# Moving the MLP output projection and the final layer norm later in each pipeline step, with the projection in another PSUM bank

A Trainium2 kernel in raw Bass, reviewed for correctness before it was run.

## The reference

~~~python
import numpy as np
import jax
import jax.numpy as jnp
def _softmax(x, axis=-1):
    return jax.nn.softmax(x, axis=axis)
def _gelu(x):
    return jax.nn.gelu(x, approximate=True)
def _silu(x):
    return jax.nn.silu(x)
def _sigmoid(x):
    return jax.nn.sigmoid(x)
def _layernorm(x, axis=-1, eps=1e-05):
    m = jnp.mean(x, axis=axis, keepdims=True)
    v = jnp.var(x, axis=axis, keepdims=True)
    return (x - m) / jnp.sqrt(v + eps)
def _scatter_add(tgt, idx, src, axis=0):
    return tgt.at[idx].add(src)
def _segment_sum(src, seg, n):
    return jax.ops.segment_sum(src, seg, n)
kernel_name = 'mk_gnn_resnorm_d1_gnn_r8_327bd9'
def setup_inputs(seed: int=0):
    np.random.seed(seed)
    _w = jnp.asarray
    def _rec_inputs():
        import jax
        import jax.numpy as jnp
        _gk = jax.random.key(seed)
        x = -0.000202 + 1 * jax.random.normal(jax.random.fold_in(_gk, 1), (12500, 128), jnp.float32)
        src = jax.random.randint(jax.random.fold_in(_gk, 2), (200000,), 0, 12500, jnp.int32)
        dst = jax.random.randint(jax.random.fold_in(_gk, 3), (200000,), 0, 12500, jnp.int32)
        _o = jnp.argsort(dst, stable=True)
        src = src[_o]
        dst = dst[_o]
        edge_attr_128 = -5.16925e-05 + 1.00005 * jax.random.normal(jax.random.fold_in(_gk, 11), (200000, 128), jnp.float32)
        return (x, src, dst, edge_attr_128)
    x, src, dst, edge_attr_128 = _rec_inputs()
    def _L0_gnn_setup():
        import jax, jax.numpy as jnp
        import numpy as np
        N, E, D, H = (6250, 100000, 128, 8)
        C = D // H
        NEG_SLOPE = 0.2
        EPS = 1e-05
        def _layer_norm(x, w):
            mu = x.mean(-1, keepdims=True)
            var = ((x - mu) ** 2).mean(-1, keepdims=True)
            return (x - mu) / jnp.sqrt(var + EPS) * w
        key = jax.random.key(seed)
        ks = jax.random.split(key, 9)
        s = 0.05
        return {'x': jax.random.normal(ks[0], (N, D), dtype=jnp.float32), 'edge_index': jax.random.randint(ks[1], (2, E), 0, N, dtype=jnp.int32), 'edge_attr': jax.random.normal(ks[2], (E, D), dtype=jnp.float32), 'ln1_w': jnp.ones((D,), jnp.float32), 'lin_l_w': jax.random.normal(ks[3], (D, D), dtype=jnp.float32) * s, 'lin_l_b': jnp.zeros((D,), jnp.float32), 'lin_r_w': jax.random.normal(ks[4], (D, D), dtype=jnp.float32) * s, 'lin_r_b': jnp.zeros((D,), jnp.float32), 'lin_edge_w': jax.random.normal(ks[5], (D, D), dtype=jnp.float32) * s, 'att': jax.random.normal(ks[6], (H, C), dtype=jnp.float32) * s, 'attn_bias': jnp.zeros((D,), jnp.float32), 'ln2_w': jnp.ones((D,), jnp.float32), 'fc_w': jax.random.normal(ks[7], (4 * D, D), dtype=jnp.float32) * s, 'proj_w': jax.random.normal(ks[8], (D, 4 * D), dtype=jnp.float32) * s}
    _L0_gnn_all = _L0_gnn_setup()
    _L0_gnn_in = {k: v for k, v in _L0_gnn_all.items() if k in ('ln1_w', 'lin_l_w', 'lin_l_b', 'lin_r_w', 'lin_r_b', 'lin_edge_w', 'att', 'attn_bias', 'ln2_w', 'fc_w', 'proj_w')}
    del _L0_gnn_all
    return {'x': x, 'src': src, 'dst': dst, 'edge_attr_128': edge_attr_128, 'L0_gnn_ln1_w': _L0_gnn_in['ln1_w'], 'L0_gnn_lin_l_w': _L0_gnn_in['lin_l_w'], 'L0_gnn_lin_l_b': _L0_gnn_in['lin_l_b'], 'L0_gnn_lin_r_w': _L0_gnn_in['lin_r_w'], 'L0_gnn_lin_r_b': _L0_gnn_in['lin_r_b'], 'L0_gnn_lin_edge_w': _L0_gnn_in['lin_edge_w'], 'L0_gnn_att': _L0_gnn_in['att'], 'L0_gnn_attn_bias': _L0_gnn_in['attn_bias'], 'L0_gnn_ln2_w': _L0_gnn_in['ln2_w'], 'L0_gnn_fc_w': _L0_gnn_in['fc_w'], 'L0_gnn_proj_w': _L0_gnn_in['proj_w']}
def reference(x, src, dst, edge_attr_128, L0_gnn_ln1_w, L0_gnn_lin_l_w, L0_gnn_lin_l_b, L0_gnn_lin_r_w, L0_gnn_lin_r_b, L0_gnn_lin_edge_w, L0_gnn_att, L0_gnn_attn_bias, L0_gnn_ln2_w, L0_gnn_fc_w, L0_gnn_proj_w):
    import jax
    import jax.numpy as jnp
    def _L0_gnn_ref(x, edge_index, edge_attr, ln1_w, lin_l_w, lin_l_b, lin_r_w, lin_r_b, lin_edge_w, att, attn_bias, ln2_w, fc_w, proj_w):
        import jax, jax.numpy as jnp
        import numpy as np
        N, E, D, H = (6250, 100000, 128, 8)
        C = D // H
        NEG_SLOPE = 0.2
        EPS = 1e-05
        def _layer_norm(x, w):
            mu = x.mean(-1, keepdims=True)
            var = ((x - mu) ** 2).mean(-1, keepdims=True)
            return (x - mu) / jnp.sqrt(var + EPS) * w
        n, d = x.shape
        h_heads, c = att.shape
        h = _layer_norm(x, ln1_w)
        xl = (h @ lin_l_w.T + lin_l_b).reshape(n, h_heads, c)
        xr = (h @ lin_r_w.T + lin_r_b).reshape(n, h_heads, c)
        e = (edge_attr @ lin_edge_w.T).reshape(-1, h_heads, c)
        src, dst = (edge_index[0], edge_index[1])
        z = jax.nn.leaky_relu(xl[src] + xr[dst] + e, NEG_SLOPE)
        logits = jnp.einsum('ehc,hc->eh', z, att)
        m = jax.lax.stop_gradient(jax.ops.segment_max(logits, dst, num_segments=n))
        num = jnp.exp(logits - m[dst])
        den = jax.ops.segment_sum(num, dst, num_segments=n)
        alpha = num / den[dst]
        msg = xl[src] * alpha[..., None]
        attn_out = jax.ops.segment_sum(msg, dst, num_segments=n).reshape(n, d) + attn_bias
        x = x + attn_out
        h2 = _layer_norm(x, ln2_w)
        x = x + jax.nn.relu(h2 @ fc_w.T) @ proj_w.T
        return x
    edge_index = jnp.stack([src, dst])
    x = _layernorm(x + _L0_gnn_ref(x, edge_index, edge_attr_128, L0_gnn_ln1_w, L0_gnn_lin_l_w, L0_gnn_lin_l_b, L0_gnn_lin_r_w, L0_gnn_lin_r_b, L0_gnn_lin_edge_w, L0_gnn_att, L0_gnn_attn_bias, L0_gnn_ln2_w, L0_gnn_fc_w, L0_gnn_proj_w), axis=-1)
    return x
_drawn_inputs = setup_inputs
def setup_inputs(seed=0):
    import zlib
    import numpy as np
    out = dict(_drawn_inputs(seed))
    spreads = {'L0_gnn_ln1_w': (1.0, 0.6),
     'L0_gnn_lin_l_b': (0.0, 0.1),
     'L0_gnn_lin_r_b': (0.0, 2.0),
     'L0_gnn_attn_bias': (0.0, 0.1),
     'L0_gnn_ln2_w': (1.0, 0.2)}
    factors = {'edge_attr_128': 8.0, 'L0_gnn_lin_r_w': 8.0, 'L0_gnn_lin_edge_w': 8.0, 'L0_gnn_att': 5.197}
    for name, (base, spread) in spreads.items():
        noise = np.random.default_rng([zlib.crc32(name.encode()), seed]).standard_normal(out[name].shape)
        drawn = base * np.exp(spread * noise) if base else spread * noise
        out[name] = jnp.asarray(drawn.astype(out[name].dtype))
    for name, factor in factors.items():
        out[name] = (out[name] * factor).astype(out[name].dtype)
    return out
~~~

## The kernel before

This version passed the check below.

Parts that the change does not touch are left out, as marked.

~~~python
from contextlib import ExitStack
import concourse.bass as bass
from concourse import mybir
P = 128
N, E, D, H = 12500, 200000, 128, 8
HC = D // H
CH = 14
EG = CH * P
G = -(-E // EG)
EP = G * EG
CW = CH + CH % 2
GROUPS = [(0, 4), (4, 4), (8, 3), (11, 3)]
SUMMED = (3,)
HALVES = [(0, 8), (8, CH - 8)]
UN = 4
NB = 3
UP = 3
BATCHES = 33
NP = BATCHES * NB * P
WT = 216
HID = 4 * D
MAX_ROUNDS = -(-(G + N // P) // UN)
MS = HC + 1
AW = H * MS
BIG = 1.0e30
EPS = 1e-05
SLOPE = 0.2
assert G <= P and G % UN == 0 and G // UN > 2 and NP >= N + P and MAX_ROUNDS * UN < WT
ALU = mybir.AluOpType
ACT = mybir.ActivationFunctionType
AX = mybir.AxisListType
# ... lines 32 to 34 left out
def gnn_kernel(nc, x, ea_t, edges, dst_row, bounds, ln1_w, wlr_t, blr, we_t, att, attn_bias,
               ln2_w, fc_t, proj_t, out):
    xl_tab = nc.dram_tensor("xl_tab", (NP, D), F32, kind="Internal").ap()
    xr_tab = nc.dram_tensor("xr_tab", (NP, 3, D), BF16, kind="Internal").ap()
    with ExitStack() as ctx:
        def sb(name, shape, dt=F32):
            return ctx.enter_context(nc.sbuf_tensor(name, shape, dt))
        def ps(name, shape, dt=F32):
            return ctx.enter_context(nc.psum_tensor(name, shape, dt))
        def sem(name):
            return ctx.enter_context(nc.semaphore(name))
        def sems(name, n):
            return [sem(f"{name}{k}") for k in range(n)]
        ident = sb("ident", [P, P])
# ... lines 49 to 111 left out
        msg = sb("msg", [P, CH * H, MS])
        accs = sb("accs", [P, 2, AW + H + 1])
        tmpa = sb("tmpa", [P, AW])
        sel = sb("sel", [P, 2, P])
        rden = sb("rden", [P, 2, H])
        attn = sb("attn", [P, D])
        xab = sb("xab", [P, D])
        x1 = sb("x1", [P, 2, D])
        y1 = sb("y1", [P, 2, D])
        st2 = sb("st2", [P, 2, 6])
        mv2 = sb("mv2", [P, 2, 2])
        ln_v = sb("ln_v", [P, 2])
        rs2 = sb("rs2", [P, 2])
        neg2 = sb("neg2", [P, 2])
        off2 = sb("off2", [P, 2])
        hn = sb("hn", [P, D])
        hnt = sb("hnt", [P, P])
        hid = sb("hid", [P, 4, P])
        ob = sb("ob", [P, 2, D])
        pz = ps("pz", [P, 2, 4, D])
        pmt = ps("pmt", [P, 2, 8 * P], BF16)
        pch = ps("pch", [P, 512])
        pag = ps("pag", [P, 512])
        pcy = ps("pcy", [P, 512])
        pnd = ps("pnd", [P, 512])
        ch_lt, ch_vt = pch[:, 0:P], pch[:, P:P + CH * H]
        ch_sh = pch[:, 0:CH * 2 * H].rearrange("p (c k) -> p c k", k=2 * H)
        ch_cand = pch[:, 240:240 + CH * (2 * H + 1)].rearrange("p (c k) -> p c k", k=2 * H + 1)
        carry, aggr = pcy[:, 0:AW + H + 1], pag[:, 0:AW]
        p_bank = (pch, pag, pcy)
        pz_rows = pz[:].rearrange("p b (t a) d -> p (b t) (a d)", a=2)
        w_loaded = sem("w_loaded")
        consts = sem("consts")
        scaled = sem("scaled")
        scaled_t = sem("table_steps")
        tables = sem("tables")
        tab_ps = sem("tab_ps")
        ptab = sem("ptab")
        px_loaded = sems("px_loaded", UP)
        p_stats = sem("p_stats")
        p_bn = sem("p_bn")
# ... lines 153 to 161 left out
        p_mid = sem("p_mid")
        p_low = sem("p_low")
        p_stored = sems("p_stored", UP)
        idx_loaded = sems("idx_loaded", UN)
        ea_loaded = sems("ea_loaded", 2)
        xw_loaded = sems("xw_loaded", UN)
        gathered = sems("gathered", UN)
        stored = sem("stored")
        pe_lt = sem("pe_lt"); pe_z = sem("pe_z"); pe_mt = sem("pe_mt"); pe_carry = sem("pe_carry")
        pe_vt = sem("pe_vt"); pe_sel = sem("pe_sel"); pe_sh = sem("pe_sh"); pe_ht = sem("pe_ht")
        pe_fc = sem("pe_fc"); pe_agg = sem("pe_agg"); pe_proj = sem("pe_proj")
        a_runf = sem("a_runf"); a_mt = sem("a_mt"); a_hi = sem("a_hi"); a_relu = sem("a_relu")
        a_ln = sem("a_ln"); a_rs = sem("a_rs"); a_m32 = sem("a_m32"); a_hnt = sem("a_hnt")
        a_hid = sem("a_hid"); a_fac = sem("a_fac"); a_exp = sem("a_exp")
        a_neg = sem("a_neg"); a_off = sem("a_off"); a_hn = sem("a_hn"); a_out = sem("a_out")
        v_dl = sem("v_dl"); v_last = sem("v_last"); v_diff = sem("v_diff"); v_m = sem("v_m")
        v_scan = sem("v_scan"); v_tmp = sem("v_tmp"); v_acc = sem("v_acc"); v_vlast = sem("v_vlast")
        v_low = sem("v_low"); v_leak = sem("v_leak"); v_att = sem("v_att"); v_lg = sem("v_lg")
        v_pen = sem("v_pen"); v_cand = sem("v_cand"); v_clow = sem("v_clow"); v_mblk = sem("v_mblk"); v_max = sem("v_max")
        v_farg = sem("v_farg"); v_mhi = sem("v_mhi"); v_mlo = sem("v_mlo"); v_dlt = sem("v_dlt"); v_dhi = sem("v_dhi")
        v_dmin = sem("v_dmin"); v_msg = sem("v_msg"); v_den = sem("v_den"); v_rden = sem("v_rden")
        v_attn = sem("v_attn"); v_xab = sem("v_xab"); v_x1 = sem("v_x1"); v_st = sem("v_st")
        v_mv = sem("v_mv"); v_y1 = sem("v_y1")
        v_y = sem("v_y"); v_sum = sem("v_sum"); v_stf = sem("v_stf"); v_mvf = sem("v_mvf")
        v_pen2 = sem("v_pen2"); v_sel = sem("v_sel")
        LOADS = 10
        PEEL = 2 * UN
# ... lines 189 to 217 left out
        sp_passed, pool_passed, dve_passed = sem("sp_passed"), sem("pool_passed"), sem("dve_passed")
        def alone(eng, passed):
            eng.sem_inc(passed, 1)
        block = ctx.enter_context(nc.Block())
        @block.sync
        def _(sp):
# ... lines 224 to 229 left out
            sp.dma_start(w_fc[:], fc_t).then_inc(w_loaded, 16)
            sp.dma_start(w_pr[:], proj_t).then_inc(w_loaded, 16)
            sp.dma_start(att_b[:], att.broadcast_to([P, D])).then_inc(w_loaded, 16)
            sp.dma_start(a_bias[:], attn_bias.broadcast_to([P, D])).then_inc(w_loaded, 16)
# ... lines 234 to 255 left out
            def step(w, j, r, lo, hi):
# ... lines 257 to 278 left out
                if lo <= 3 < hi:
                    s = (j - 3) % UN
                    if not (isinstance(w, int) and w < UN + 3):
                        sp.wait_ge(v_y1, done(w, UN + 3))
                        alone(sp, sp_passed)
                    base = sp.value_load(item_i[0:1, 1, bass.ds(w - 3, 1)], min_val=0, max_val=N)
                    sp.dma_start(xw[:, s], x[bass.ds(base, P), :]).then_inc(xw_loaded[s], 16)
                if lo <= 6 < hi:
                    base = sp.value_load(item_i[0:1, 1, bass.ds(w - 6, 1)], min_val=0, max_val=N)
                    sp.wait_ge(a_out, done(w, 6))
                    alone(sp, sp_passed)
                    if not (isinstance(w, int) and w == 6):
                        sp.wait_ge(stored, (w - 6) * 16)
                        alone(sp, sp_passed)
                    sp.dma_start(out[bass.ds(base, P), :], ob[:, (j - 6) % 2]).then_inc(stored, 16)
            n_items = items(sp, step, 7)
            sp.wait_ge(stored, n_items * 16)
            alone(sp, sp_passed)
        @block.gpsimd
# ... lines 298 to 332 left out
        def _(pe):
# ... lines 334 to 337 left out
            pe.matmul(pch[:, 0:WT], ones[:], tabs[:, 0, :], start=True, stop=True).then_inc(tab_ps, 1)
            pe.matmul(pag[:, 0:WT], ones[:], tabs[:, 1, :], start=True, stop=True).then_inc(tab_ps, 1)
            pe.matmul(pnd[:, 0:WT], ones[:], tabs[:, 2, :], start=True, stop=True).then_inc(tab_ps, 1)
            pe.wait_ge(ptab, 3)
            pe.matmul(pch[:, 0:1], ones[:], bnd_f[:, 0:1], start=True, stop=True).then_inc(tab_ps, 1)
            pe.wait_ge(scaled, 3)
            pe.wait_ge(tables, 1)
            def p_step(b, t, s, lo, hi):
                if lo <= 1 < hi:
# ... lines 347 to 350 left out
                    for n in range(NB):
                        ins = pe.transpose(p_bank[k][:, n * P:(n + 1) * P], phn[:, k, n], ident[:])
                    ins.then_inc(p_tr, 1)
                    pe.wait_ge(p_ht, b)
                    if not (isinstance(b, int) and b < 2):
                        pe.wait_ge(p_add, b - 1)
                    for n in range(NB):
                        ins = pe.matmul(pz_rows[:, n], pht[:, k, n * P:(n + 1) * P], w_lr[:],
                                        start=n % 2 == 0, stop=n % 2 == 1 or n == NB - 1)
                    ins.then_inc(p_mm, 1)
            batches(pe, p_step, 2)
            def z_start(w, j, q):
                c0, n = GROUPS[q]
                if isinstance(w, int) and w == 1 and q < 2:
                    pe.wait_ge(p_add, BATCHES)
                else:
                    pe.wait_ge(v_leak, group(w, q - 2))
                for k in range(n):
                    pe.matmul(pz[:, q % 2, k], ea[:, (j - 1) % 2, (c0 + k) * P:(c0 + k + 1) * P], w_e[:], start=k == 0, stop=False)
                    if q not in SUMMED:
                        pe.matmul(pz[:, q % 2, k], ident[:], gx[:, (j - 1) % UN, c0 + k], start=False, stop=False)
            def z_end(w, j, q):
                c0, n = GROUPS[q]
                for k in range(n):
                    for part in range(3):
                        ins = pe.matmul(pz[:, q % 2, k], mt[:, (j - 1) % UN, (c0 + k) * P:(c0 + k + 1) * P],
                                        xrw[:, (j - 1) % 2, part], start=False, stop=k == n - 1 and part == 2)
                ins.then_inc(pe_z, 1)
            def sums(u):
                for k in range(CH):
                    ins = pe.matmul(aggr, m32[:, u, k], msg[:, k * H:(k + 1) * H].rearrange("p a b -> p (a b)"),
                                    start=k == 0, stop=k == CH - 1)
                ins.then_inc(pe_agg, 1)
            def step(w, j, r, lo, hi):
                p, a, b, c, d = (lo <= k < hi for k in range(5))
                v, u = (j - 2) % 2, (j - 3) % 2
                if a:
                    pe.wait_ge(ea_loaded[(j - 1) % 2], in_slot(r, j, 1, 2, 32))
                    pe.wait_ge(gathered[(j - 1) % UN], in_slot(r, j, 1, UN, 16 * CH))
                    z_start(w, j, 0)
                    pe.wait_ge(a_mt, done(w, 1, 2, 2))
                    z_end(w, j, 0)
                if b:
                    pe.wait_ge(v_lg, done(w, 2, 2, 2))
                    pe.transpose(ch_lt[0:CH * H], lg[:, v, :], ident[:]).then_inc(pe_lt, 1)
                if d:
                    pe.wait_ge(a_hid, done(w, 4))
                    for k in range(4):
                        ins = pe.matmul(pnd[:, 0:D], hid[:, k], w_pr[:, k], start=k == 0, stop=k == 3)
                    ins.then_inc(pe_proj, 1)
                if a:
                    z_start(w, j, 1)
                    z_end(w, j, 1)
                if b:
                    pe.wait_ge(v_scan, done(w, 2))
                    pe.transpose(ch_vt, scan[0:CH * H, :], ident[0:CH * H, 0:CH * H]).then_inc(pe_vt, 1)
                if c:
                    pe.wait_ge(v_msg, done(w, 3))
                    pe.wait_ge(a_m32, done(w, 3))
                    sums(u)
                if a:
                    z_start(w, j, 2)
                    z_end(w, j, 2)
                if b:
                    pe.wait_ge(v_low, done(w, 2))
                    pe.wait_ge(a_hi, done(w, 2))
                    for k in range(CH):
                        ins = pe.matmul(ch_cand[:, k], m16[:, (j - 2) % UN, :, k], vs[:, (j - 2) % UN, k],
                                        start=True, stop=True, skip_group_check=True)
                    ins.then_inc(pe_sel, 1)
                if a:
                    z_start(w, j, 3)
                    z_end(w, j, 3)
                if b:
                    if c:
                        pe.wait_ge(v_acc, done(w, 3))
                        pe.wait_ge(v_sel, done(w, 3))
                    pe.matmul(carry, sel[:, u], accs[:, u], start=True, stop=True).then_inc(pe_carry, 1)
                if p:
                    pe.wait_ge(v_m, done(w, 0))
                    if not (isinstance(w, int) and w < 1):
                        pe.wait_ge(a_mt, done(w, 1, 2, 2))
                    for k in range(CH):
                        ins = pe.transpose(pmt[:, k // 8, (k % 8) * P:(k % 8 + 1) * P], m16[:, j, :, k], ident16[:])
                        if k in (7, CH - 1):
                            ins.then_inc(pe_mt, 1)
                if c:
                    pe.wait_ge(a_hn, done(w, 3))
                    pe.transpose(pnd[:, 0:P], hn[:], ident[:]).then_inc(pe_ht, 1)
                if b:
                    pe.wait_ge(v_mlo, done(w, 2))
                    for k in range(CH):
                        ins = pe.matmul(ch_sh[:, k], mt[:, (j - 2) % UN, k * P:(k + 1) * P], ms[:],
                                        start=True, stop=True, skip_group_check=True)
                    ins.then_inc(pe_sh, 1)
                if c:
                    pe.wait_ge(a_hnt, done(w, 3))
                    for k in range(4):
                        ins = pe.matmul(pnd[:, k * P:(k + 1) * P], w_fc[:, k * P:(k + 1) * P], hnt[:],
                                        start=k == 0, stop=k == 3)
                    ins.then_inc(pe_fc, 1)
            items(pe, step, 5)
        @block.scalar
        def _(act):
            nc.scalar.preload_act_table_set("natural_log_exp_and_others")
            act.wait_ge(tables, 1)
            def p_step(b, t, s, lo, hi):
                if lo <= 0 < hi:
                    act.wait_ge(p_stats, NB * b + NB)
                    if not (isinstance(b, int) and b < UP):
                        act.wait_ge(p_hn, b - (UP - 1))
                    nc.scalar.activation(plv[:, s], pmv[:, s, :, 1], ACT.Ln, bias=eps_t[:]).then_inc(p_ln, 1)
                    act.wait_ge(p_ln, b + 1)
                    nc.scalar.activation(prs[:, s], plv[:, s], ACT.Exp, scale=-0.5).then_inc(p_rstd, 1)
                if lo <= 1 < hi:
                    k = (s - 1) % UP
                    act.wait_ge(p_tr, b)
                    if not (isinstance(b, int) and b < UP + 1):
                        act.wait_ge(p_mm, b - UP)
                    nc.scalar.activation(pht[:, k], p_bank[k][:, 0:NB * P], ACT.Copy).then_inc(p_ht, 1)
                if lo <= 2 < hi:
                    k = (s - 2) % UP
                    act.wait_ge(p_add, b - 1)
                    if not (isinstance(b, int) and b < UP + 2):
                        act.wait_ge(p_stored[k], (t + (s - 2) // UP) * 32)
                    nc.scalar.activation(pxr[:, k, :, 0], pf[:, k, :, D:2 * D], ACT.Copy).then_inc(p_hi, 1)
                    act.wait_ge(p_res, b - 1)
                    nc.scalar.activation(pxr[:, k, :, 1], pres[:, k], ACT.Copy).then_inc(p_mid, 1)
            batches(act, p_step, 3)
            def relu(w, q):
                c0, n = GROUPS[q]
                if not (isinstance(w, int) and w < 2):
                    act.wait_ge(v_leak, group(w, q - 4))
                if q in SUMMED:
                    act.wait_ge(v_sum, done(w, 1, SUMMED.index(q) + 1, len(SUMMED)))
                else:
                    act.wait_ge(pe_z, group(w, q))
                nc.scalar.activation(zr[:, c0:c0 + n], zl[:, c0:c0 + n] if q in SUMMED else pz[:, q % 2, 0:n],
                                     ACT.Relu).then_inc(a_relu, 1)
            def normalise(k, ready, at, rows, to, signal):
                act.wait_ge(*ready)
                nc.scalar.activation(neg2[:, k:k + 1], mv2[:, k, 0:1], ACT.Copy, scale=-1.0).then_inc(a_neg, 1)
                nc.scalar.activation(ln_v[:, k:k + 1], mv2[:, k, 1:2], ACT.Ln, bias=eps_t[:]).then_inc(a_ln, 1)
                act.wait_ge(a_ln, at)
                nc.scalar.activation(rs2[:, k:k + 1], ln_v[:, k:k + 1], ACT.Exp, scale=-0.5).then_inc(a_rs, 1)
                act.wait_ge(a_neg, at)
                act.wait_ge(a_rs, at)
                nc.scalar.activation(off2[:, k:k + 1], neg2[:, k:k + 1], ACT.Identity, scale=rs2[:, k:k + 1]).then_inc(a_off, 1)
                act.wait_ge(a_off, at)
                nc.scalar.activation(to, rows, ACT.Identity, scale=rs2[:, k:k + 1], bias=off2[:, k:k + 1]).then_inc(signal, 1)
            def step(w, j, r, lo, hi):
                p, a, b, c, d = (lo <= k < hi for k in range(5))
                n, i, v, u, y = j % 2, (j - 1) % 2, (j - 2) % 2, (j - 3) % 2, (j - 4) % 2
                if a:
                    relu(w, 0)
                    relu(w, 1)
                if b:
                    act.wait_ge(v_vlast, done(w, 2))
                    nc.scalar.activation(vs[:, (j - 2) % UN, :, 0:H], vlast[:], ACT.Copy).then_inc(a_hi, 1)
                if d:
                    if not (isinstance(w, int) and w < 6):
                        act.wait_ge(stored, (w - 5) * 16)
                    normalise(1, (v_mvf, done(w, 4)), done(w, 4, 2, 2), y1[:, y], ob[:, y], a_out)
                if a:
                    act.wait_ge(v_m, done(w, 1))
                    if c:
                        act.wait_ge(pe_agg, done(w, 3))
                    nc.scalar.activation(m32[:, i], m16[:, (j - 1) % UN].rearrange("p n c -> p c n")[:, 0:CH], ACT.Copy).then_inc(a_m32, 1)
                    relu(w, 2)
                if p:
                    act.wait_ge(v_diff, done(w, 0))
                    nc.scalar.activation(runf[0:CH * H, n], runf[0:CH * H, n], ACT.Copy, scale=BIG).then_inc(a_runf, 1)
                if c:
                    normalise(0, (v_mv, done(w, 3)), done(w, 3, 1, 2), x1[:, u], hn[:], a_hn)
                if c:
                    act.wait_ge(pe_ht, done(w, 3))
                    nc.scalar.activation(hnt[:], pnd[:, 0:P], ACT.Copy).then_inc(a_hnt, 1)
                if a:
                    relu(w, 3)
                if b:
                    act.wait_ge(v_farg, done(w, 2))
                    nc.scalar.activation(fac[:, v], farg[:], ACT.Exp).then_inc(a_fac, 1)
                if p:
                    for k, (c0, m) in enumerate(HALVES):
                        act.wait_ge(pe_mt, w * 2 + (k + 1))
                        nc.scalar.activation(mt[:, j, c0 * P:(c0 + m) * P], pmt[:, k, 0:m * P],
                                             ACT.Copy).then_inc(a_mt, 1)
                if b:
                    act.wait_ge(v_dmin, done(w, 2))
                    if c:
                        act.wait_ge(pe_agg, done(w, 3))
                    nc.scalar.activation(msg[:, :, HC], dmin[:], ACT.Exp).then_inc(a_exp, 1)
                if c:
                    act.wait_ge(pe_fc, done(w, 3))
                    nc.scalar.activation(hid[:].rearrange("p a n -> p (a n)"), pnd[:], ACT.Relu).then_inc(a_hid, 1)
            items(act, step, 5)
        @block.vector
        def _(dve):
            V = nc.vector
            dve.wait_ge(w_loaded, 16 * LOADS)
            dve.wait_ge(consts, 6)
            t = [0]
            def link(ins):
                t[0] += 1
                ins.then_inc(scaled_t, 1)
                dve.wait_ge(scaled_t, t[0])
            link(V.tensor_tensor(bnd_d[:], bnd[:, 1:2], bnd[:, 0:1], ALU.subtract))
            link(V.tensor_scalar(bnd_d[:], bnd_d[:], 7, None, ALU.arith_shift_right))
            V.tensor_scalar(bnd_f[:, 0:1], bnd_d[:], 1.0, None, ALU.add).then_inc(ptab, 1)
            dve.wait_ge(tab_ps, 1)
            link(V.tensor_copy(bnd_f[:, 1:2], pch[:, 0:1]))
            link(V.tensor_tensor(bnd_f[:, 2:3], bnd_f[:, 1:2], bnd_f[:, 0:1], ALU.subtract))
            link(V.tensor_copy(bnd_f[:, 3:4], bnd[:, 0:1]))
            link(V.scalar_tensor_tensor(bnd_f[:, 4:5], bnd_f[:, 2:3], -float(P), bnd_f[:, 3:4], ALU.mult, ALU.add))
            link(V.tensor_scalar(tabs[:, 3, :], iota_w[:], bnd_f[:, 2:3], None, ALU.is_ge))
            link(V.scalar_tensor_tensor(tabs[:, 1, :], iota_w[:], bnd_f[:, 1:2], tabs[:, 3, :], ALU.is_lt, ALU.mult))
            link(V.tensor_scalar(tabs[:, 3, :], iota_w[:], float(P), bnd_f[:, 4:5], ALU.mult, ALU.add))
            link(V.tensor_tensor(tabs[:, 0, :], tabs[:, 3, :], tabs[:, 1, :], ALU.mult))
            V.tensor_scalar(tabs[:, 2, :], iota_w[:], bnd_f[:, 1:2], None, ALU.is_ge).then_inc(ptab, 1)
            dve.wait_ge(tab_ps, 4)
            link(V.tensor_scalar(tabs[:, 3, :], pag[:, 0:WT], -float(N), float(N), ALU.mult, ALU.add))
            link(V.tensor_tensor(base_f[:], tabs[:, 3, :], pch[:, 0:WT], ALU.add))
            link(V.tensor_scalar(item_i[:, 0, :], pnd[:, 0:WT], float(G - 1), None, ALU.min))
            link(V.tensor_copy(item_i[:, 1, :], base_f[:]))
            link(V.memset(delta_f[:], 0.0))
# ... lines 576 to 578 left out
            link(V.tensor_scalar(cnt_f[:, 0, :], iota_w[:, 0:P], float(UN), bnd_f[:, 5:6], ALU.mult, ALU.is_lt))
            link(V.tensor_reduce(bnd_f[:, 6:7], cnt_f[:, 0, :], AX.X, ALU.add))
            link(V.tensor_scalar(more_i[:], bnd_f[:, 6:7], float(-(G // UN)), None, ALU.add))
            V.tensor_scalar(w_lr[:], w_lr[:], ln1[:], None, ALU.mult).then_inc(scaled, 1)
            V.tensor_scalar(w_fc[:], w_fc[:], ln2[:], None, ALU.mult).then_inc(scaled, 1)
# ... lines 584 to 589 left out
            link(V.memset(vs[:], 0.0))
            V.memset(eps_t[:], EPS).then_inc(tables, 1)
            dve.wait_ge(tables, 1)
            def p_step(b, t, s, lo, hi):
                if lo <= 0 < hi:
                    dve.wait_ge(px_loaded[s], 16 * t + 16)
                    for n in range(NB):
                        ins = V.bn_stats(pst[:, s, n], px[:, s, n])
                    ins.then_inc(p_bn, 1)
                if lo <= 1 < hi:
                    k = (s - 1) % UP
# ... lines 601 to 603 left out
                    for n in range(NB):
                        ins = V.tensor_scalar(phn[:, k, n], px[:, k, n], pmv[:, k, n, 0:1], prs[:, k, n:n + 1],
                                              ALU.subtract, ALU.mult)
                    ins.then_inc(p_hn, 1)
                if lo <= 0 < hi:
                    dve.wait_ge(p_bn, b + 1)
                    alone(dve, dve_passed)
                    for n in range(NB):
                        V.bn_aggr(pmv[:, s, n], pst[:, s, n]).then_inc(p_stats, 1)
                if lo <= 2 < hi:
                    k = (s - 2) % UP
# ... lines 615 to 617 left out
                    V.tensor_tensor(pf[:, k], pz_rows[:, 0:NB], b_lr[:].unsqueeze(1).broadcast_to([P, NB, 2 * D]),
                                    ALU.add).then_inc(p_add, 1)
            batches(dve, p_step, 3)
            def add_xl(w, j, q):
                c0, n = GROUPS[q]
                dve.wait_ge(pe_z, group(w, q))
                V.tensor_tensor(zl[:, c0:c0 + n], pz[:, q % 2, 0:n], gx[:, (j - 1) % UN, c0:c0 + n], ALU.add).then_inc(v_sum, 1)
            def leaky(w, q):
                c0, n = GROUPS[q]
                dve.wait_ge(a_relu, group(w, q))
                V.scalar_tensor_tensor(zl[:, c0:c0 + n], zl[:, c0:c0 + n] if q in SUMMED else pz[:, q % 2, 0:n],
                                       SLOPE / (1.0 - SLOPE), zr[:, c0:c0 + n],
                                       ALU.mult, ALU.add).then_inc(v_leak, 1)
            def times_att(w, q):
                c0, n = GROUPS[q]
# ... lines 633 to 635 left out
            def logits(w, j, half):
                c0, n = HALVES[half]
                dve.wait_ge(v_att, group(w, 2 * half + 1))
                V.tensor_reduce(lg[:, (j - 1) % 2, c0 * H:(c0 + n) * H],
                                zl[:, c0:c0 + n].rearrange("p c (h k) -> p (c h) k", k=HC), AX.X, ALU.add).then_inc(v_lg, 1)
            def step(w, j, r, lo, hi):
                p, a, b, c, d = (lo <= k < hi for k in range(5))
                n, v, u, y = j % 2, (j - 2) % 2, (j - 3) % 2, (j - 4) % 2
                xu = (j - 3) % UN
                if b:
                    dve.wait_ge(pe_lt, done(w, 2))
                    dve.wait_ge(a_runf, done(w, 2))
                    V.tensor_tensor_scan(scan[0:CH * H, :], runf[0:CH * H, v], ch_lt[0:CH * H], -BIG,
                                         ALU.add, ALU.max).then_inc(v_scan, 1)
                if a:
                    leaky(w, 0)
                if d:
                    dve.wait_ge(v_y1, done(w, 4))
                    dve.wait_ge(pe_proj, done(w, 4))
                    V.tensor_tensor(y1[:, y], y1[:, y], pnd[:, 0:D], ALU.add).then_inc(v_y, 1)
                if a:
                    times_att(w, 0)
                if c:
                    V.tensor_scalar(sel[:, u, 0:1], iota_p[:], delta_f[:, bass.ds(w - 3, 1)], None,
                                    ALU.is_equal).then_inc(v_sel, 1)
                if p:
                    dve.wait_ge(idx_loaded[j], in_slot(r, j, 0, UN, 32))
                    V.tensor_scalar(dl[:, n], edg[:, j, 1], base_f[:, bass.ds(w, 1)], None, ALU.subtract).then_inc(v_dl, 1)
                if d:
                    dve.wait_ge(v_y, done(w, 4))
                    V.bn_stats(st2[:, 1], y1[:, y]).then_inc(v_stf, 1)
                if b:
                    dve.wait_ge(pe_vt, done(w, 2))
                    V.tensor_tensor(vlast[:], ch_vt.rearrange("p (c h) -> p c h", h=H),
                                    vs[:, (j - 2) % UN, :, H:H + 1].broadcast_to([P, CH, H]), ALU.mult).then_inc(v_vlast, 1)
                if d:
                    dve.wait_ge(v_stf, done(w, 4))
                    alone(dve, dve_passed)
                    V.bn_aggr(mv2[:, 1], st2[:, 1]).then_inc(v_mvf, 1)
                if a:
                    leaky(w, 1)
                if b:
                    dve.wait_ge(a_hi, done(w, 2))
                    V.tensor_tensor(vs[:, (j - 2) % UN, :, H + 1:2 * H + 1], vlast[:], vs[:, (j - 2) % UN, :, 0:H],
                                    ALU.subtract).then_inc(v_low, 1)
                if a:
                    times_att(w, 1)
                if p:
                    dve.wait_ge(v_dl, done(w, 0))
                    V.tensor_tensor(m16[:, j], dl[:, n].unsqueeze(1).broadcast_to([P, P, CW]), node_no[:],
                                    ALU.is_equal).then_inc(v_m, 1)
                if a:
                    logits(w, j, 0)
                if c:
                    dve.wait_ge(pe_agg, done(w, 3))
                    dve.wait_ge(v_tmp, done(w, 3))
                    V.tensor_tensor(accs[:, u, 0:AW], tmpa[:], aggr, ALU.add).then_inc(v_acc, 1)
                if c:
                    dve.wait_ge(xw_loaded[xu], in_slot(r, j, 3, UN, 16))
                    V.tensor_tensor(xab[:], xw[:, xu], a_bias[:], ALU.add).then_inc(v_xab, 1)
                if c:
                    dve.wait_ge(v_acc, done(w, 3))
                    V.tensor_scalar(rden[:, 0], accs[:, u, HC:AW:MS], 1e-30, None, ALU.max).then_inc(v_den, 1)
                if p:
                    V.tensor_tensor(vs[:, j, :, H], edg[:, j, 1, 0:CH], edg[:, j, 2, 0:CH], ALU.not_equal).then_inc(v_last, 1)
# ... lines 701 to 706 left out
                if c:
                    dve.wait_ge(v_rden, done(w, 3))
                    V.tensor_tensor(attn[:].rearrange("p (h k) -> p h k", k=HC),
                                    accs[:, u, 0:AW].rearrange("p (h k) -> p h k", k=MS)[:, :, 0:HC],
                                    rden[:, 1].unsqueeze(2).broadcast_to([P, H, HC]), ALU.mult).then_inc(v_attn, 1)
                if b:
                    dve.wait_ge(pe_sel, done(w, 2))
                    V.tensor_scalar(pen[:], ch_cand[:, :, H], -1.0, BIG,
                                    ALU.add, ALU.mult).then_inc(v_pen, 1)
                if c:
                    dve.wait_ge(v_attn, done(w, 3))
                    V.tensor_tensor(x1[:, u], attn[:], xab[:], ALU.add).then_inc(v_x1, 1)
                if b:
                    dve.wait_ge(v_pen, done(w, 2))
                    V.tensor_tensor(cand_low[:], ch_cand[:, :, H + 1:2 * H + 1],
                                    pen[:].unsqueeze(2).broadcast_to([P, CH, H]), ALU.add).then_inc(v_clow, 1)
                if c:
                    dve.wait_ge(v_x1, done(w, 3))
                    V.bn_stats(st2[:, 0], x1[:, u]).then_inc(v_st, 1)
                if a:
                    leaky(w, 2)
                if b:
                    dve.wait_ge(v_clow, done(w, 2))
                    V.tensor_tensor(cand[:], ch_cand[:, :, 0:H], cand_low[:], ALU.add).then_inc(v_cand, 1)
                if c:
                    dve.wait_ge(v_st, done(w, 3))
                    alone(dve, dve_passed)
                    V.bn_aggr(mv2[:, 0], st2[:, 0]).then_inc(v_mv, 1)
                if b:
                    dve.wait_ge(pe_carry, done(w, 2))
                    V.tensor_scalar(pen2[:], carry[:, AW + H:AW + H + 1], -1.0, BIG, ALU.add, ALU.mult).then_inc(v_pen2, 1)
                    dve.wait_ge(v_cand, done(w, 2))
                    V.tensor_reduce(mblk[:], cand[:].rearrange("p c h -> p h c"), AX.X, ALU.max).then_inc(v_mblk, 1)
                if a:
                    times_att(w, 2)
                if b:
                    dve.wait_ge(v_mblk, done(w, 2))
                    dve.wait_ge(v_pen2, done(w, 2))
                    V.scalar_tensor_tensor(accs[:, v, AW:AW + H], carry[:, AW:AW + H], pen2[:], mblk[:],
                                           ALU.add, ALU.max).then_inc(v_max, 1)
                    dve.wait_ge(v_max, done(w, 2))
                    V.tensor_copy(ms[:, 0:H], accs[:, v, AW:AW + H]).then_inc(v_mhi, 1)
                    V.scalar_tensor_tensor(farg[:], carry[:, AW:AW + H], pen2[:], accs[:, v, AW:AW + H],
                                           ALU.add, ALU.subtract).then_inc(v_farg, 1)
                    dve.wait_ge(v_mhi, done(w, 2))
                    V.tensor_tensor(ms[:, H:2 * H], accs[:, v, AW:AW + H], ms[:, 0:H], ALU.subtract).then_inc(v_mlo, 1)
                if c:
                    V.tensor_tensor(y1[:, u], x1[:, u], xw[:, xu], ALU.add).then_inc(v_y1, 1)
                if a:
                    add_xl(w, j, 3)
                if b:
                    dve.wait_ge(pe_sh, done(w, 2))
                    V.tensor_tensor(dlt_hi[:], lg[:, v].rearrange("p (c h) -> p c h", h=H), ch_sh[:, :, 0:H],
                                    ALU.subtract).then_inc(v_dhi, 1)
                if b:
                    dve.wait_ge(v_dhi, done(w, 2))
                    V.tensor_tensor(dlt[:].rearrange("p (c h) -> p c h", h=H), dlt_hi[:], ch_sh[:, :, H:2 * H],
                                    ALU.subtract).then_inc(v_dlt, 1)
                if a:
                    leaky(w, 3)
                if b:
                    dve.wait_ge(v_dlt, done(w, 2))
                    V.tensor_scalar(dmin[:], dlt[:], 0.0, None, ALU.min).then_inc(v_dmin, 1)
                if a:
                    times_att(w, 3)
                if b:
                    dve.wait_ge(a_fac, done(w, 2))
                    V.tensor_tensor(tmpa[:].rearrange("p (h k) -> p h k", k=MS),
                                    carry[:, 0:AW].rearrange("p (h k) -> p h k", k=MS),
                                    fac[:, v].unsqueeze(2).broadcast_to([P, H, MS]), ALU.mult).then_inc(v_tmp, 1)
                if a:
                    logits(w, j, 1)
                if b:
                    dve.wait_ge(a_exp, done(w, 2))
                    V.tensor_tensor(msg[:, :, 0:HC], gx[:, (j - 2) % UN].rearrange("p c (h k) -> p (c h) k", k=HC),
                                    msg[:, :, HC:MS].broadcast_to([P, CH * H, HC]), ALU.mult).then_inc(v_msg, 1)
            items(dve, step, 5)
def kernel(x, src, dst, edge_attr_128, L0_gnn_ln1_w, L0_gnn_lin_l_w, L0_gnn_lin_l_b, L0_gnn_lin_r_w,
# ... lines 785 to 827 left out
    args = {k: nc.dram_tensor(f"{k}_in", v.shape, mybir.dt.from_np(v.dtype), kind="ExternalInput").ap()
            for k, v in arrays.items()}
    out = nc.dram_tensor("out_rows", (NP, D), F32, kind="ExternalOutput").ap()
# ... lines 831 to 834 left out
~~~

## The change

The last stage of the item pipeline (projection matmul, residual add, final layer norm) is moved to a later place in each step of PE, ACT and DVE, so that the segment-softmax chain is no longer held up behind it. The projection result leaves `pnd` and goes into free columns of the aggregation bank as `mlp_out = pag[:, 256:256 + D]`. The two layer norms now run in the opposite order within an ACT step. Their helper semaphores `a_ln`, `a_rs`, `a_neg` and `a_off` are therefore split into one per norm, each counting one increment per item.

~~~diff
--- before.py
+++ after.py
@@ -136,9 +136,9 @@
         pnd = ps("pnd", [P, 512])
         ch_lt, ch_vt = pch[:, 0:P], pch[:, P:P + CH * H]
         ch_sh = pch[:, 0:CH * 2 * H].rearrange("p (c k) -> p c k", k=2 * H)
         ch_cand = pch[:, 240:240 + CH * (2 * H + 1)].rearrange("p (c k) -> p c k", k=2 * H + 1)
-        carry, aggr = pcy[:, 0:AW + H + 1], pag[:, 0:AW]
+        carry, aggr, mlp_out = pcy[:, 0:AW + H + 1], pag[:, 0:AW], pag[:, 256:256 + D]
         p_bank = (pch, pag, pcy)
         pz_rows = pz[:].rearrange("p b (t a) d -> p (b t) (a d)", a=2)
         w_loaded = sem("w_loaded")
         consts = sem("consts")
@@ -170,11 +170,12 @@
         pe_lt = sem("pe_lt"); pe_z = sem("pe_z"); pe_mt = sem("pe_mt"); pe_carry = sem("pe_carry")
         pe_vt = sem("pe_vt"); pe_sel = sem("pe_sel"); pe_sh = sem("pe_sh"); pe_ht = sem("pe_ht")
         pe_fc = sem("pe_fc"); pe_agg = sem("pe_agg"); pe_proj = sem("pe_proj")
         a_runf = sem("a_runf"); a_mt = sem("a_mt"); a_hi = sem("a_hi"); a_relu = sem("a_relu")
-        a_ln = sem("a_ln"); a_rs = sem("a_rs"); a_m32 = sem("a_m32"); a_hnt = sem("a_hnt")
+        a_m32 = sem("a_m32"); a_hnt = sem("a_hnt")
         a_hid = sem("a_hid"); a_fac = sem("a_fac"); a_exp = sem("a_exp")
-        a_neg = sem("a_neg"); a_off = sem("a_off"); a_hn = sem("a_hn"); a_out = sem("a_out")
+        a_ln = sems("a_ln", 2); a_rs = sems("a_rs", 2); a_neg = sems("a_neg", 2); a_off = sems("a_off", 2)
+        a_hn = sem("a_hn"); a_out = sem("a_out")
         v_dl = sem("v_dl"); v_last = sem("v_last"); v_diff = sem("v_diff"); v_m = sem("v_m")
         v_scan = sem("v_scan"); v_tmp = sem("v_tmp"); v_acc = sem("v_acc"); v_vlast = sem("v_vlast")
         v_low = sem("v_low"); v_leak = sem("v_leak"); v_att = sem("v_att"); v_lg = sem("v_lg")
         v_pen = sem("v_pen"); v_cand = sem("v_cand"); v_clow = sem("v_clow"); v_mblk = sem("v_mblk"); v_max = sem("v_max")
@@ -392,13 +393,8 @@
                     z_end(w, j, 0)
                 if b:
                     pe.wait_ge(v_lg, done(w, 2, 2, 2))
                     pe.transpose(ch_lt[0:CH * H], lg[:, v, :], ident[:]).then_inc(pe_lt, 1)
-                if d:
-                    pe.wait_ge(a_hid, done(w, 4))
-                    for k in range(4):
-                        ins = pe.matmul(pnd[:, 0:D], hid[:, k], w_pr[:, k], start=k == 0, stop=k == 3)
-                    ins.then_inc(pe_proj, 1)
                 if a:
                     z_start(w, j, 1)
                     z_end(w, j, 1)
                 if b:
@@ -433,8 +429,13 @@
                     for k in range(CH):
                         ins = pe.transpose(pmt[:, k // 8, (k % 8) * P:(k % 8 + 1) * P], m16[:, j, :, k], ident16[:])
                         if k in (7, CH - 1):
                             ins.then_inc(pe_mt, 1)
+                if d:
+                    pe.wait_ge(a_hid, done(w, 4))
+                    for k in range(4):
+                        ins = pe.matmul(mlp_out, hid[:, k], w_pr[:, k], start=k == 0, stop=k == 3)
+                    ins.then_inc(pe_proj, 1)
                 if c:
                     pe.wait_ge(a_hn, done(w, 3))
                     pe.transpose(pnd[:, 0:P], hn[:], ident[:]).then_inc(pe_ht, 1)
                 if b:
@@ -488,16 +489,16 @@
                 nc.scalar.activation(zr[:, c0:c0 + n], zl[:, c0:c0 + n] if q in SUMMED else pz[:, q % 2, 0:n],
                                      ACT.Relu).then_inc(a_relu, 1)
             def normalise(k, ready, at, rows, to, signal):
                 act.wait_ge(*ready)
-                nc.scalar.activation(neg2[:, k:k + 1], mv2[:, k, 0:1], ACT.Copy, scale=-1.0).then_inc(a_neg, 1)
-                nc.scalar.activation(ln_v[:, k:k + 1], mv2[:, k, 1:2], ACT.Ln, bias=eps_t[:]).then_inc(a_ln, 1)
-                act.wait_ge(a_ln, at)
-                nc.scalar.activation(rs2[:, k:k + 1], ln_v[:, k:k + 1], ACT.Exp, scale=-0.5).then_inc(a_rs, 1)
-                act.wait_ge(a_neg, at)
-                act.wait_ge(a_rs, at)
-                nc.scalar.activation(off2[:, k:k + 1], neg2[:, k:k + 1], ACT.Identity, scale=rs2[:, k:k + 1]).then_inc(a_off, 1)
-                act.wait_ge(a_off, at)
+                nc.scalar.activation(neg2[:, k:k + 1], mv2[:, k, 0:1], ACT.Copy, scale=-1.0).then_inc(a_neg[k], 1)
+                nc.scalar.activation(ln_v[:, k:k + 1], mv2[:, k, 1:2], ACT.Ln, bias=eps_t[:]).then_inc(a_ln[k], 1)
+                act.wait_ge(a_ln[k], at)
+                nc.scalar.activation(rs2[:, k:k + 1], ln_v[:, k:k + 1], ACT.Exp, scale=-0.5).then_inc(a_rs[k], 1)
+                act.wait_ge(a_neg[k], at)
+                act.wait_ge(a_rs[k], at)
+                nc.scalar.activation(off2[:, k:k + 1], neg2[:, k:k + 1], ACT.Identity, scale=rs2[:, k:k + 1]).then_inc(a_off[k], 1)
+                act.wait_ge(a_off[k], at)
                 nc.scalar.activation(to, rows, ACT.Identity, scale=rs2[:, k:k + 1], bias=off2[:, k:k + 1]).then_inc(signal, 1)
             def step(w, j, r, lo, hi):
                 p, a, b, c, d = (lo <= k < hi for k in range(5))
                 n, i, v, u, y = j % 2, (j - 1) % 2, (j - 2) % 2, (j - 3) % 2, (j - 4) % 2
@@ -506,12 +507,8 @@
                     relu(w, 1)
                 if b:
                     act.wait_ge(v_vlast, done(w, 2))
                     nc.scalar.activation(vs[:, (j - 2) % UN, :, 0:H], vlast[:], ACT.Copy).then_inc(a_hi, 1)
-                if d:
-                    if not (isinstance(w, int) and w < 6):
-                        act.wait_ge(stored, (w - 5) * 16)
-                    normalise(1, (v_mvf, done(w, 4)), done(w, 4, 2, 2), y1[:, y], ob[:, y], a_out)
                 if a:
                     act.wait_ge(v_m, done(w, 1))
                     if c:
                         act.wait_ge(pe_agg, done(w, 3))
@@ -520,9 +517,9 @@
                 if p:
                     act.wait_ge(v_diff, done(w, 0))
                     nc.scalar.activation(runf[0:CH * H, n], runf[0:CH * H, n], ACT.Copy, scale=BIG).then_inc(a_runf, 1)
                 if c:
-                    normalise(0, (v_mv, done(w, 3)), done(w, 3, 1, 2), x1[:, u], hn[:], a_hn)
+                    normalise(0, (v_mv, done(w, 3)), done(w, 3), x1[:, u], hn[:], a_hn)
                 if c:
                     act.wait_ge(pe_ht, done(w, 3))
                     nc.scalar.activation(hnt[:], pnd[:, 0:P], ACT.Copy).then_inc(a_hnt, 1)
                 if a:
@@ -542,8 +539,12 @@
                     nc.scalar.activation(msg[:, :, HC], dmin[:], ACT.Exp).then_inc(a_exp, 1)
                 if c:
                     act.wait_ge(pe_fc, done(w, 3))
                     nc.scalar.activation(hid[:].rearrange("p a n -> p (a n)"), pnd[:], ACT.Relu).then_inc(a_hid, 1)
+                if d:
+                    if not (isinstance(w, int) and w < 6):
+                        act.wait_ge(stored, (w - 5) * 16)
+                    normalise(1, (v_mvf, done(w, 4)), done(w, 4), y1[:, y], ob[:, y], a_out)
             items(act, step, 5)
         @block.vector
         def _(dve):
             V = nc.vector
@@ -648,31 +649,20 @@
                     V.tensor_tensor_scan(scan[0:CH * H, :], runf[0:CH * H, v], ch_lt[0:CH * H], -BIG,
                                          ALU.add, ALU.max).then_inc(v_scan, 1)
                 if a:
                     leaky(w, 0)
-                if d:
-                    dve.wait_ge(v_y1, done(w, 4))
-                    dve.wait_ge(pe_proj, done(w, 4))
-                    V.tensor_tensor(y1[:, y], y1[:, y], pnd[:, 0:D], ALU.add).then_inc(v_y, 1)
                 if a:
                     times_att(w, 0)
                 if c:
                     V.tensor_scalar(sel[:, u, 0:1], iota_p[:], delta_f[:, bass.ds(w - 3, 1)], None,
                                     ALU.is_equal).then_inc(v_sel, 1)
                 if p:
                     dve.wait_ge(idx_loaded[j], in_slot(r, j, 0, UN, 32))
                     V.tensor_scalar(dl[:, n], edg[:, j, 1], base_f[:, bass.ds(w, 1)], None, ALU.subtract).then_inc(v_dl, 1)
-                if d:
-                    dve.wait_ge(v_y, done(w, 4))
-                    V.bn_stats(st2[:, 1], y1[:, y]).then_inc(v_stf, 1)
                 if b:
                     dve.wait_ge(pe_vt, done(w, 2))
                     V.tensor_tensor(vlast[:], ch_vt.rearrange("p (c h) -> p c h", h=H),
                                     vs[:, (j - 2) % UN, :, H:H + 1].broadcast_to([P, CH, H]), ALU.mult).then_inc(v_vlast, 1)
-                if d:
-                    dve.wait_ge(v_stf, done(w, 4))
-                    alone(dve, dve_passed)
-                    V.bn_aggr(mv2[:, 1], st2[:, 1]).then_inc(v_mvf, 1)
                 if a:
                     leaky(w, 1)
                 if b:
                     dve.wait_ge(a_hi, done(w, 2))
@@ -753,12 +743,19 @@
                 if c:
                     V.tensor_tensor(y1[:, u], x1[:, u], xw[:, xu], ALU.add).then_inc(v_y1, 1)
                 if a:
                     add_xl(w, j, 3)
+                if d:
+                    dve.wait_ge(v_y1, done(w, 4))
+                    dve.wait_ge(pe_proj, done(w, 4))
+                    V.tensor_tensor(y1[:, y], y1[:, y], mlp_out, ALU.add).then_inc(v_y, 1)
                 if b:
                     dve.wait_ge(pe_sh, done(w, 2))
                     V.tensor_tensor(dlt_hi[:], lg[:, v].rearrange("p (c h) -> p c h", h=H), ch_sh[:, :, 0:H],
                                     ALU.subtract).then_inc(v_dhi, 1)
+                if d:
+                    dve.wait_ge(v_y, done(w, 4))
+                    V.bn_stats(st2[:, 1], y1[:, y]).then_inc(v_stf, 1)
                 if b:
                     dve.wait_ge(v_dhi, done(w, 2))
                     V.tensor_tensor(dlt[:].rearrange("p (c h) -> p c h", h=H), dlt_hi[:], ch_sh[:, :, H:2 * H],
                                     ALU.subtract).then_inc(v_dlt, 1)
@@ -766,8 +763,12 @@
                     leaky(w, 3)
                 if b:
                     dve.wait_ge(v_dlt, done(w, 2))
                     V.tensor_scalar(dmin[:], dlt[:], 0.0, None, ALU.min).then_inc(v_dmin, 1)
+                if d:
+                    dve.wait_ge(v_stf, done(w, 4))
+                    alone(dve, dve_passed)
+                    V.bn_aggr(mv2[:, 1], st2[:, 1]).then_inc(v_mvf, 1)
                 if a:
                     times_att(w, 3)
                 if b:
                     dve.wait_ge(a_fac, done(w, 2))
~~~

## The check

The check is the build for the chip, then a run in the instruction-level simulator with its race detector on. The run must end, and the outputs must be finite and agree with the reference within bounds. The ways it can end:

A. it passes
B. a data race: two accesses to the same memory (SBUF, PSUM or DRAM) that nothing orders, a PSUM bank conflict among them
C. a semaphore race: a wait that different increments can meet, or an increment or clear that is not ordered with a wait and can change what the wait sees
D. deadlock or hang: instructions wait on each other for ever, whether the build finds the cycle, the simulator stops, or the run times out
E. NaN or inf turns up in an output or on the way
F. wrong values: finite, but they differ from the reference by more than the check allows
G. a read of memory that was never written or still holds another tile's data, or an access out of bounds
H. the build refuses the kernel: no space, an operand or instruction that the hardware rules do not allow, or a check of the builder such as low-precision accumulation
I. the chip stops the program with an error

## The review, before the run

The stage order assumed is that step w runs p, a, b, c, d for items w to w-4. The body of `items` is not shown. The `lo` argument and `sp.wait_ge(stored, n_items * 16)` imply a drain: with n items, step n+1 runs b, c, d; step n+2 runs c, d; step n+3 runs d.

**Semaphore counts.** On ACT the order is now norm 0 for item w-3, then norm 1 for item w-4. One shared counter at `done(w, 3, 1, 2)` would no longer fit. With `a_ln[k]` and the others split, each gains one per item, and the targets `done(w, 3)` and `done(w, 4)` match. Four more semaphores should fit in the 256 on the core, of which some are reserved.

**Deadlock.** PE's projection waits for `a_hid` from ACT's previous step. DVE's add waits for `pe_proj`, which PE reaches after `v_acc`, `v_sel` and `v_m`, all earlier in the DVE step. ACT's `v_mvf` wait is last in its step, after `a_fac` and `a_exp`. No cycle found.

**`pnd`, `hid`.** PE waits for `a_hid` of item w-4 before it transposes into `pnd`. It reads `hid` before the `pe_fc` that lets ACT overwrite it. Safe.

**`pag` layout and accumulation.** `aggr` takes columns 0 to 135 and `mlp_out` 256 to 383, inside one 2 KiB bank. The `sums` group has stopped before the projection's `start` clears the bank's written bits, and the data stays. Safe.

**`pag`, steady state.** DVE reads `aggr` after `pe_agg`; PE then writes `mlp_out`. Between them PE has `pe.wait_ge(v_acc, done(w, 3))`. The next `sums` waits for `v_msg`, which DVE issues after its `mlp_out` read. Ordered.

**`pag`, drain.** That `v_acc` wait stands under `if b:` and then `if c:`. At step n+2, b is false while c and d are true.
- PE runs `sums(u)` and signals `pe_agg`. It then waits only for `a_hid` of item n-2, signalled by ACT in step n+1, and starts `pe.matmul(mlp_out, ...)`.
- DVE, released by the same `pe_agg`, runs `V.tensor_tensor(accs[:, u, 0:AW], tmpa[:], aggr, ALU.add)`.
- PE therefore writes and DVE reads the same bank on all partitions, and nothing orders them. They are also likely to overlap in time, since `a_hid` was met before the 14 matmuls of `sums` ended.
- The Trainium skill's PSUM page says such accesses collide even at disjoint columns of a bank. Before the change the projection was in `pnd`, so this could not happen.

**`mlp_out`, steps n+2 and n+3.** At n+3 PE rewrites `mlp_out` after `a_hid` of item n-1. That chain goes back to `v_mv`, which DVE issues before it reads `mlp_out` for item n-2. The `v_msg` wait that orders this in steady state is absent, so this is an unordered write after read on the same bytes, though unlikely to overlap in time.

**`y1` and `mv2[:, 1]`, drain.** Norm 1 is now the end of ACT's step.
- In full steps, DVE's `a_relu` or `a_hi` wait of the next step orders its rewrite after ACT's read.
- At n+2 both are gone. DVE writes `y1[:, u]` for item n-1 into the buffer of item n-3, which ACT's norm 1 reads at the end of step n+1.
- DVE's remaining waits (`pe_agg`, `xw_loaded`, `pe_proj`) lead back only to ACT work before that norm. In the old order `a_hn` followed norm 1 and closed this.

**`ob`.** ACT still waits for `stored` at `(w - 5) * 16` before it reuses a buffer. Safe.

**Numerics, shapes.** The arithmetic, dtypes and extents are unchanged.

The place that deserves the least trust is the projection into `pag` in the drain step with c and d but no b. The race detector should report it, or one of the same-byte pairs above.

Chances: A 7%, B 86%, C 2%, D 2%, E 0.5%, F 1%, G 0.5%, H 1%, I 0%.
Forecast: B

## The result

The version failed with a data race.

~~~text
PsumBankConflict: PSUM bank conflict (core 0): DVE READ(pag) and the earlier PE WRITE(pag) both use PSUM bank 5, partitions 0-31, and nothing orders them: the earlier instruction is PE instruction #15314 and engine DVE is only synchronized with PE instructions through #15310. Two engines may not access one 2048-byte PSUM bank within the same 32-partition quadrant at the same time, reads included and whether or not their bytes overlap (here partitions 0-127 on PE and 0-127 on DVE): the bank is one single-ported RAM per partition and the hardware does not arbitrate. On trn2 the NEFF runs to completion and NRT reports TRAINIUM_NC_ERROR_TYPE_PSUM_COLLISION (NRT_EXEC_COMPLETED_WITH_ERR, code 1004), a colliding read can return corrupted data and a colliding Activation or DVE write is mostly dropped; measured for every pairing of a PE write, an Activation read or write and a DVE read or write in one block, clean across quadrants and across banks. Order the two with a semaphore wait, or put them on different banks. (neuron-cc's scheduler fences such pairs, in a pass concourse does not run; Tile serializes the accesses to each PSUM bank.)
Prior Instruction I-4195 :  PE Matmult out=[dt.float32@pag_set+256:[[512, 128], [1, 128]]] in=[dt.float32@w_pr_set+384:[[512, 128], [1, 128]], dt.float32@hid_set+384:[[512, 128], [1, 128]]] start_tensor_calc=False stop_tensor_calc=True tile_size=(128, 128) tile_position=(0, 0)  update:S[pe_proj]++1
Current Instruction I-6590 : DVE TensorTensor wait:S[v_tmp]>=R[DVE_tmp_6409] out=[dt.float32@accs_set+145:[[290, 128], [1, 136]]] in=[dt.float32@tmpa_set:[[136, 128], [1, 136]], dt.float32@pag_set:[[512, 128], [1, 136]]] op=AluOpType.add  update:S[v_acc]++1
~~~

## The repair

A later version passed the same check. Against the failing version:

~~~diff
--- before.py
+++ after.py
@@ -426,18 +426,22 @@
                     pe.wait_ge(v_m, done(w, 0))
                     if not (isinstance(w, int) and w < 1):
                         pe.wait_ge(a_mt, done(w, 1, 2, 2))
                     for k in range(CH):
                         ins = pe.transpose(pmt[:, k // 8, (k % 8) * P:(k % 8 + 1) * P], m16[:, j, :, k], ident16[:])
                         if k in (7, CH - 1):
                             ins.then_inc(pe_mt, 1)
                 if d:
                     pe.wait_ge(a_hid, done(w, 4))
+                    if c:
+                        pe.wait_ge(v_acc, done(w, 3))
+                    else:
+                        pe.wait_ge(v_y, done(w, 5))
                     for k in range(4):
                         ins = pe.matmul(mlp_out, hid[:, k], w_pr[:, k], start=k == 0, stop=k == 3)
                     ins.then_inc(pe_proj, 1)
                 if c:
                     pe.wait_ge(a_hn, done(w, 3))
                     pe.transpose(pnd[:, 0:P], hn[:], ident[:]).then_inc(pe_ht, 1)
                 if b:
                     pe.wait_ge(v_mlo, done(w, 2))
                     for k in range(CH):
@@ -735,22 +739,26 @@
                     V.scalar_tensor_tensor(accs[:, v, AW:AW + H], carry[:, AW:AW + H], pen2[:], mblk[:],
                                            ALU.add, ALU.max).then_inc(v_max, 1)
                     dve.wait_ge(v_max, done(w, 2))
                     V.tensor_copy(ms[:, 0:H], accs[:, v, AW:AW + H]).then_inc(v_mhi, 1)
                     V.scalar_tensor_tensor(farg[:], carry[:, AW:AW + H], pen2[:], accs[:, v, AW:AW + H],
                                            ALU.add, ALU.subtract).then_inc(v_farg, 1)
                     dve.wait_ge(v_mhi, done(w, 2))
                     V.tensor_tensor(ms[:, H:2 * H], accs[:, v, AW:AW + H], ms[:, 0:H], ALU.subtract).then_inc(v_mlo, 1)
                 if c:
+                    if not (isinstance(w, int) and w < 5):
+                        dve.wait_ge(a_out, done(w, 5))
                     V.tensor_tensor(y1[:, u], x1[:, u], xw[:, xu], ALU.add).then_inc(v_y1, 1)
                 if a:
                     add_xl(w, j, 3)
                 if d:
+                    if not c:
+                        dve.wait_ge(a_out, done(w, 5))
                     dve.wait_ge(v_y1, done(w, 4))
                     dve.wait_ge(pe_proj, done(w, 4))
                     V.tensor_tensor(y1[:, y], y1[:, y], mlp_out, ALU.add).then_inc(v_y, 1)
                 if b:
                     dve.wait_ge(pe_sh, done(w, 2))
                     V.tensor_tensor(dlt_hi[:], lg[:, v].rearrange("p (c h) -> p c h", h=H), ch_sh[:, :, 0:H],
                                     ALU.subtract).then_inc(v_dhi, 1)
                 if d:
                     dve.wait_ge(v_y, done(w, 4))
~~~

## Which parts matter

Each of these was run through the same check:

- only the part of the repair at lines 435 to 435 (from `for k in range(4):`) of the failing version: failed with a data race ("RaceCondition: Single-core race (core 0) / WRITE(y1) without proper synchronization with prior op READ(y1) which is Activation instruction #2724, but this WRITE is only synchronized with Activation instructions through #2718. / Prior Instruction I-5130 : ACT Activation wait:S[a_off1]>=R[Activation_tmp_5043] out=[dt.float32@ob_set+128:[[256, 128], [1, 128]]] in=[dt.float32@y1_set+128:[[256, 128], [1, 128]], dt.float32@off2_set+1:[[2, 128], [1, 1]], dt.float32@rs2_set+1:[[2, 128], [1, 1]], 0] func=ActivationFunctionType.Identity  update:S[a_out]++1")
- only the part of the repair at lines 744 to 744 (from `V.tensor_tensor(y1[:, u], x1[:, u], xw[:, xu], ALU.add).then_inc(v_y1,`) of the failing version: failed with a data race, as before
- only the part of the repair at lines 748 to 748 (from `dve.wait_ge(v_y1, done(w, 4))`) of the failing version: failed with a data race, as before
- the repair without its part at lines 435 to 435 (from `for k in range(4):`) of the failing version: failed with a data race, as before
- the repair without its part at lines 744 to 744 (from `V.tensor_tensor(y1[:, u], x1[:, u], xw[:, xu], ALU.add).then_inc(v_y1,`) of the failing version: failed with a data race ("RaceCondition: Single-core race (core 0) / WRITE(y1) without proper synchronization with prior op READ(y1) which is Activation instruction #2724, but this WRITE is only synchronized with Activation instructions through #2718. / Prior Instruction I-5130 : ACT Activation wait:S[a_off1]>=R[Activation_tmp_5043] out=[dt.float32@ob_set+128:[[256, 128], [1, 128]]] in=[dt.float32@y1_set+128:[[256, 128], [1, 128]], dt.float32@off2_set+1:[[2, 128], [1, 1]], dt.float32@rs2_set+1:[[2, 128], [1, 1]], 0] func=ActivationFunctionType.Identity  update:S[a_out]++1")
- the repair without its part at lines 748 to 748 (from `dve.wait_ge(v_y1, done(w, 4))`) of the failing version: failed with a data race ("RaceCondition: Single-core race (core 0) / WRITE(mv2) without proper synchronization with prior op READ(mv2) which is Activation instruction #2732, but this WRITE is only synchronized with Activation instructions through #2731. / Prior Instruction I-5149 : ACT Activation wait:S[v_mvf]>=R[Activation_tmp_5038] out=[dt.float32@neg2_set+1:[[2, 128], [1, 1]]] in=[dt.float32@mv2_set+2:[[4, 128], [1, 1]], 0, -1, 0] func=ActivationFunctionType.Copy  update:S[a_neg1]++1")

## Why

**The fault.** The change puts two users into one PSUM bank and leaves one step of the drain without an order between them.
- `mlp_out` is `pag[:, 256:256 + D]`, and `aggr` is `pag[:, 0:AW]`. The columns are disjoint but the bank is the same.
- In a full step, PE waits for DVE's read of `aggr` before it starts the projection. That wait is `pe.wait_ge(v_acc, done(w, 3))`. It was written for the carry matmul and stands under `if b:` and then `if c:`.
- The projection stands under `if d:` alone.

With n items, stages c and d run without b in step n+2.

**Order of events.**
1. PE runs `sums(u)` and raises `pe_agg`.
2. PE waits only for `a_hid`, which ACT raised in the step before, and issues four matmuls into `mlp_out`.
3. DVE, released by the same `pe_agg`, reads `aggr` in `V.tensor_tensor(accs[:, u, 0:AW], tmpa[:], aggr, ALU.add)`.

**The numbers agree.** The reported write is the fourth projection matmul (`w_pr_set+384`), PE #15314. DVE is synchronized through #15310, which is four instructions earlier. So the last matmul of `sums` directly precedes the projection. With b on, the 14 `ch_cand` matmuls and the carry matmul would lie between them.

**Two further races.** The runs of parts uncover them. Both come from moving norm 1 to the end of ACT's step.
- **`y1`, step n+2.** The repair at line 435 alone gives WRITE(y1) against ACT #2724, with DVE synchronized through #2718. Step n+1 on ACT ends with exp, hid and the five activations of norm 1. If #2724 is the last of these, hid is #2719 and exp is #2718. DVE knew of `a_exp` and of nothing later. It overwrote `y1` for item n-1 in the slot that norm 1 of item n-3 could still be reading.
- **`mv2[:, 1]`, step n+3.** Without the part at line 748, the read is ACT #2732 and DVE is synchronized through #2731. Counting on from #2724, step n+2 has norm 0 at #2725 to #2729, hnt at #2730, hid at #2731 and norm 1's first read of `mv2` at #2732. DVE reaches its `bn_aggr` for item n-1 through `pe_proj`, which reaches back only to `a_hid`.

In the old order norm 1 came before `a_exp` and `a_hid` in ACT's step, so these signals covered its reads.

**The repair.**
- Line 435: `pe.wait_ge(v_acc, done(w, 3))` under `if c:` removes the reported conflict. The `else` branch, `pe.wait_ge(v_y, done(w, 5))`, holds back the rewrite of `mlp_out` in step n+3 until DVE has read the item before.
- Line 744: `dve.wait_ge(a_out, done(w, 5))` removes the `y1` race. Items w-5 and w-3 share a slot.
- Line 748: the same wait under `if not c:` removes the `mv2` race.

Each wait is on the completion of the access being protected or, for `mv2`, of a later activation of the same norm that itself waits for those reads, so these are cures and do not merely silence the check. All three parts are needed: leaving out any one fails.

The split of `a_ln`, `a_rs`, `a_neg` and `a_off`, and the `stored` wait, are the same in the failing and the repaired version. They have nothing to do with the fault.

**Not settled.** No run separates the two branches at line 435. That the `v_y` branch is needed follows from the code only. The body of `items` is left out, so the step names n+2 and n+3 rest on the instruction counts above.

## On a chip

Yes, if the accesses overlap in time, which the code allows because PE can start the projection right after the `sums` that release DVE's read. The Trainium skill's PSUM page measures a TensorE write against a VectorE read in one bank and quadrant, disjoint columns included: status 1004, with the colliding read mostly returning wrong data, which here would go into `accs` for the last item. By the code, the `y1` and `mv2` races could also change values, but no chip run of any of the three is shown.

## The review in hindsight

The forecast B was right, and the review named the pair the tool reported. The deciding step was asking under which conditions the existing wait stands: "That `v_acc` wait stands under `if b:` and then `if c:`. At step n+2, b is false while c and d are true."

It also foresaw the `y1` race in the right step, between item n-1 and item n-3, and the runs of parts confirm it.

One flaw is real. The paragraph headed "`y1` and `mv2[:, 1]`, drain" works out only `y1` at n+2. The `mv2` race that remains once the other two parts are in place is one step later: `bn_aggr` for item n-1 at n+3 against norm 1 of item n-2. Following `pe_proj` back to `a_hid`, and seeing that `a_hid` now comes before norm 1 in ACT's step, would have shown it.

A smaller point is that the review lists `pe_proj` among DVE's remaining waits without saying that, in step n+2 of DVE's code, it comes after the `y1[:, u]` write and before the `mv2[:, 1]` write.

## What to carry to other kernels

When a stage of a software pipeline is moved, list for each of its accesses the wait that orders it, and note under which stage conditions that wait stands. A wait that belongs to another stage vanishes in the drain steps where that stage is off, so trace the last steps one by one. Moving a read to the end of an engine's step also takes it out of the cover of the signals of that step that used to follow it. Free columns of a PSUM bank are not a free bank: a write and a read by two engines in the same bank and 32-partition quadrant need an order even where their bytes are disjoint.
